# A change to a kernel

A Trainium2 kernel in raw Bass. Each change is traced through the code before it is run; then its result is given, and at the end why.

## The inputs

From the reference program:

~~~python
kernel_name = 'mk_decoder_preln_d2_seqx_r8_1dfb91'
~~~

The reference program's inputs, by name, type and shape:

~~~text
x: float32 [8, 128, 128]
ctx_1024: float32 [8, 128, 128]
mask_Bx1xSxS2_ik1: int32 [8, 1, 128, 128]
L0_attn_W_in: float32 [128, 128]
L0_attn_W_val: float32 [128, 128]
L0_attn_W_q: float32 [128, 128]
L0_attn_W_mix: float32 [4, 128]
L0_attn_W_rout: float32 [128, 128]
L0_attn_W_up: float32 [128, 128]
L0_attn_W_gate: float32 [128, 128]
L0_attn_W_down: float32 [128, 128]
L0_attn_logit_decay: float32 [4, 32]
L0_attn_initial_state: float32 [4, 32]
L0_xattn_Wq: float32 [128, 128]
L0_xattn_bq: float32 [128]
L0_xattn_Wk: float32 [128, 128]
L0_xattn_bk: float32 [128]
L0_xattn_Wv: float32 [128, 128]
L0_xattn_bv: float32 [128]
L0_xattn_Wo: float32 [128, 128]
L0_xattn_bo: float32 [128]
L0_ffn_router_w: float32 [16, 128]
L0_ffn_bias: float32 [16]
L0_ffn_gate_w: float32 [16, 128, 128]
L0_ffn_up_w: float32 [16, 128, 128]
L0_ffn_down_w: float32 [16, 128, 128]
L0_ffn_sh_gate_w: float32 [128, 256]
L0_ffn_sh_up_w: float32 [128, 256]
L0_ffn_sh_down_w: float32 [256, 128]
L1_attn_lt_w_in: float32 [384, 128]
L1_attn_lt_b_in: float32 [384]
L1_attn_lt_w_out: float32 [128, 128]
L1_attn_lt_b_out: float32 [128]
L1_attn_st_w_in: float32 [384, 128]
L1_attn_st_b_in: float32 [384]
L1_attn_st_w_out: float32 [128, 128]
L1_attn_st_b_out: float32 [128]
L1_attn_protos: float32 [8, 128]
L1_attn_fus_w: float32 [128, 256]
L1_attn_fus_b: float32 [128]
L1_ffn_centroids: float32 [8, 128]
L1_ffn_W1: float32 [8, 128, 512]
L1_ffn_b1: float32 [8, 512]
L1_ffn_W2: float32 [8, 512, 128]
L1_ffn_b2: float32 [8, 128]
~~~

## The kernel

This version passes the check below. Parts that the changes do not touch are left out, as marked.

~~~python
from contextlib import ExitStack
import concourse.bass as bass
from concourse import mybir
F32 = mybir.dt.float32
F16 = mybir.dt.float16
BF16 = mybir.dt.bfloat16
I32 = mybir.dt.int32
ALU = mybir.AluOpType
ACT = mybir.ActivationFunctionType
X = mybir.AxisListType.X
B, S, D = 8, 128, 128
H, HD = 16, 8
G, J = 4, 4
SLOT = 32
SPLIT_ROWS = 24
BITS = 6
# ... lines 17 to 23 left out
HALF = 4
# ... lines 25 to 30 left out
        self.kind, self.i, self.n, self.norm = kind, i, n, norm
def one(ap):
    return ap.rearrange("p a n -> p (a n)")
def program(nc, A, out):
    ctx = ExitStack()
    with ctx:
        def sb(name, shape, dt=F32):
            return ctx.enter_context(nc.sbuf_tensor(name, shape, dt))
# ... lines 39 to 42 left out
        x_all = sb("x_all", [128, B, D])
        xn = sb("xn", [128, B, D])
        xnT_all = sb("xnT_all", [128, B * S])
        xnT = sb("xnT", [128, 2 * S])
        stats = sb("stats", [128, B, 6])
        mv = sb("mv", [128, B, 2])
        ln_var = sb("ln_var", [128, HALF])
        minus_half = sb("minus_half", [128, HALF])
        rstd = sb("rstd", [128, B])
        ident = sb("ident", [128, 128])
        ident_h = sb("ident_h", [128, 128], F16)
        ident_b = sb("ident_b", [128, 128], BF16)
        ones_f = sb("ones_f", [128, 128], F16)
        ones_h = sb("ones_h", [2, 128], F16)
        rope = sb("rope", [128, 512])
        small = sb("small", [128, 24 + 2 * BITS * SEGS])
        wa = sb("wa", [128, 7 * D + NS])
        decay_in = sb("decay_in", [128, 2])
        wb = sb("wb", [128, 6 * D])
        wd = sb("wd", [128, 10 * D + SEGS])
        bias_in = sb("bias_in", [2, 2176])
        bias_hi = sb("bias_hi", [2, 2176], F16)
        bias = sb("bias", [2, 2176], F16)
        lt_bo = sb("lt_bo", [128, 1])
        r_w = sb("r_w", [128, E0 + E1])
        r_bias = sb("r_bias", [128, E0])
        b2_sb = sb("b2_sb", [E1, D])
        wg = sb("wg", [128, B * S])
        cand = sb("cand", [128, B * S])
        local_gate = sb("local_gate", [128, B * S])
        states = sb("states", [128, B * S])
# ... lines 74 to 80 stand in the diff
        qkv = sb("qkv", [128, 2, 3 * D])
        rope_c = sb("rope_c", [128, 2, 2 * D])
        rope_s = sb("rope_s", [128, 2, 2 * D])
        q_stack = sb("q_stack", [128, 2, H * SLOT], F16)
        k_stack = sb("k_stack", [128, 2, H * SLOT], F16)
# ... lines 86 to 92 stand in the diff
        p_hi = sb("p_hi", [128, 2, 2, 1024], F16)
        p_lo = sb("p_lo", [128, 2, 2, 1024], F16)
        weighted_sb = sb("weighted_sb", [128, 2, 2, S])
        num_sum = sb("num_sum", [128, 2, 2, S])
        inv_sum = sb("inv_sum", [128, 2, S])
        aoT = sb("aoT", [128, 3, 2, S])
        longT = sb("longT", [128, 2, S])
        short = sb("short", [128, 2, D])
        shortT = sb("shortT", [128, 2, S])
        lone = sb("lone", [128, 2, 2, 2])
        lone_x = sb("lone_x", [128, 2, 2, D])
        seg_m = sb("seg_m", [128, 2, 4])
        seg_c = sb("seg_c", [128, 2, SEGS])
        onehot = sb("onehot", [128, 2, SEGS], F16)
        seg_cnt = sb("seg_cnt", [128, 2, SEGS])
        seg_code = sb("seg_code", [128, 2, 2 * BITS, SEGS])
        seg_bits = sb("seg_bits", [128, 2, 2 * BITS])
        masked = sb("masked", [128, 2, S])
        mask_any = sb("mask_any", [128, 2, 2])
        mask_b = sb("mask_b", [128, 2, 2, S], BF16)
        rstd_any = sb("rstd_any", [128, HALF])
        sg = sb("sg", [128, B, E0])
        sg_b = sb("sg_b", [128, B, E0])
        pairs = sb("pairs", [128, B * 4, 6])
        grp = sb("grp", [128, B, 4])
        cmp_a = sb("cmp_a", [128, B * 4, 4])
        cmp_b = sb("cmp_b", [128, B * 4, 4])
        g_rank = sb("g_rank", [128, B, 4])
        g_sel = sb("g_sel", [128, B, 4])
        g_out = sb("g_out", [128, B, 4])
        ranked = sb("ranked", [128, B, E0 + PAD])
# ... lines 124 to 132 left out
        gatesT = sb("gatesT", [E1, B * S])
        xT_hi = sb("xT_hi", [128, B * S], F16)
        xT_lo = sb("xT_lo", [128, B * S], F16)
        w0 = sb("w0", [128, DEPTH, 3 * 128])
        w0_hi = sb("w0_hi", [128, DEPTH, 3 * 128], F16)
        w0_lo = sb("w0_lo", [128, DEPTH, 3 * 128], F16)
        silu_h = sb("silu_h", [128, DEPTH, 512])
        gated = sb("gated", [128, DEPTH, 512])
        gated_hi = sb("gated_hi", [128, DEPTH, 512], F16)
        gated_lo = sb("gated_lo", [128, DEPTH, 512], F16)
        w1 = sb("w1", [128, 2, 2 * 512 + FC1])
        w1_hi = sb("w1_hi", [128, 2, 2 * 512], F16)
        w1_lo = sb("w1_lo", [128, 2, 2 * 512], F16)
# ... lines 146 to 148 left out
        bk7h = bk7[:, :].bitcast(F16)
# ... lines 150 to 171 left out
        u_hi, u_lo, u_stack_ps, u_qkT, u_s, u_max, u_mhi, u_m, u_qm_ps, u_qmT = (
            sem("u_" + n) for n in ("hi", "lo", "stack_ps", "qkT", "s", "max", "mhi", "m", "qm_ps", "qmT"))
        u_st, u_exp, u_vpad, u_av, u_avs, u_rsum, u_norm = (
# ... lines 175 to 196 left out
        KIND = {"cross": 0, "long": 0, "segment": 1, "given": 2}
# ... lines 198 to 205 left out
        def given(j):
            return Pair("given", j, UNITS_D + 2 * B + 2 * j, B // 2 + j)
        def slot_of(p):
            return 2 if p.kind == "given" and p.i % 2 == 0 else 0
# ... lines 210 to 219 left out
        def parts(p, s):
            if p.kind == "given":
                return xn[:, slot_of(p) + s, :], ctx_tok[:, p.i % 2, s, :], ctx_tok[:, p.i % 2, s, :]
            return qkv[:, s, 0:D], qkv[:, s, D:2 * D], qkv[:, s, 2 * D:]
# ... lines 224 to 229 left out
        def attention_de(stage):
            n = B // 2
            order = [pair(j) for j in range(n) for pair in (long, segment)] + [given(j) for j in range(n)]
# ... lines 233 to 246 left out
        def _(sp):
            for h in range(2):
                half = slice(HALF * h, HALF * (h + 1))
                sp.dma_start(x_all[:, half, :], A["x"][half].rearrange("b s d -> s b d")).then_inc(ld_x[h], 16)
# ... lines 251 to 267 left out
            def move_weighted(n):
# ... lines 269 to 272 left out
                for half in range(2):
                    sp.dma_start(num_sum[64 * half:64 * half + 64, s, :, :], weighted_sb[:, s, half, :])\
# ... lines 275 to 290 left out
            for n in range(UNITS_D, given(0).n):
                move_weighted(n)
            for i in range(2, B // 2):
                sp.wait_ge(u_vpad, given(i - 2).n + 2)
                sp.wait_ge(e_any, 3 * (i - 2) + 1)
                load_pair(i)
                for n in range(given(i - 2).n, given(i - 1).n):
                    move_weighted(n)
            for n in range(given(B // 2 - 2).n, given(B // 2 - 1).n + 2):
# ... lines 300 to 310 left out
        def _(pool):
# ... lines 312 to 328 left out
            pool.memset(k_seg[:, :, :].rearrange("p s (h c) -> p s h c", c=SLOT)[:, :, :, 30:32], MAX_SCALE)
# ... lines 330 to 339 left out
            pool.memset(k_stack[:, :, :].rearrange("p s (h c) -> p s h c", c=SLOT)[:, :, :, 24:26], MAX_SCALE)\
# ... lines 341 to 349 left out
            heads = lambda a: a.rearrange("p (h c) -> p h c", c=HD)
            def copy_values(p, s):
# ... lines 352 to 355 left out
                elif p.kind == "given":
# ... lines 357 to 362 left out
                pool.tensor_copy(own(s, 0), heads(v)).then_inc(u_vpad, 1)
            def split_high(p, s):
# ... lines 365 to 369 left out
                twice = lambda a: heads(a).unsqueeze(2).to_broadcast([128, H, 2, HD])
                if p.kind == "cross":
                    pool.wait_ge(rope_m, n + 1)
                elif p.kind == "given":
# ... lines 374 to 377 left out
                if n >= 2:
                    back = 2 if p.kind == "cross" or p.kind == "given" and p.i or n < UNITS_D + 2 else 4
# ... lines 380 to 382 left out
            def segment_rows(p):
                pool.wait_ge(d_bits_m, p.i + 1)
                for k, stack in enumerate((q_seg, k_seg)):
                    for s in range(2):
                        row = stack[:, s, :].rearrange("p (h c) -> p h c", c=SLOT)[:, :, SPLIT_ROWS:SPLIT_ROWS + BITS]
# ... lines 388 to 390 left out
            def split_low(r, s):
                q_all, k_all, _ = stacks_of(r)
                qq, kk, _ = parts(r, s)
                qs = q_all[:, s, :].rearrange("p (h c) -> p h c", c=SLOT)
                ks = k_all[:, s, :].rearrange("p (h c) -> p h c", c=SLOT)
                pool.wait_ge(u_hi, r.n + s + 1)
                pool.tensor_tensor(qs[:, :, 16:24], heads(qq), qs[:, :, 0:8], ALU.subtract)
                pool.tensor_tensor(ks[:, :, 8:16], heads(kk), ks[:, :, 0:8], ALU.subtract).then_inc(u_lo, 1)
            def stage(r, p, q, nxt=None, late=None, ahead=None, last=None):
# ... lines 400 to 410 left out
                if nxt and nxt.kind != "given":
# ... lines 412 to 415 left out
                if nxt and nxt.kind == "given":
# ... lines 417 to 423 left out
                if r and r.kind == "given" and r.i >= 2:
# ... lines 425 to 455 left out
        def _(act):
            def evac_xT(dst, src, count):
                act.wait_ge(xnT_ps, count)
                act.activation(dst, src, ACT.Copy).then_inc(xnT_sb, 1)
            def evac_parts(ffn, h):
                t, bank = slice(h * 512, (h + 1) * 512), (bk5, bk6)[h][:, :]
                evac_xT(xnT_all[:, t], bank, XT_OF[ffn] + h + 1)
                act.activation(xT_hi[:, t], bank, ACT.Copy).then_inc(x_hi, 1)
# ... lines 464 to 473 left out
            for k, (dst, banks) in enumerate(((cand, (bank_c, bank_d)), (local_gate, (bk4[:, :], bk5[:, :])))):
                for h in range(2):
                    act.wait_ge(a_proj, 3 + 2 * k + h)
                    act.activation(dst[:, h * 512:(h + 1) * 512], banks[h], ACT.Silu).then_inc(a_silu, 1)
            for h in range(2):
                act.wait_ge(a_qs, h + 1)
                act.activation(wg[:, h * 512:(h + 1) * 512], wg[:, h * 512:(h + 1) * 512], ACT.Silu)\
                   .then_inc(a_rs, 1)
            def weights_high(e, count, slot):
                act.wait_ge(ld_w0[slot], 16 * count)
                if not (isinstance(e, int) and e < DEPTH):
                    act.wait_ge(c_y, 2 * e - 4 if not isinstance(e, int) else
                                1 + max(n for n in range(2 * E0ALL) if place(n)[0] == e - DEPTH))
                act.activation(w0_hi[:, slot, :], w0[:, slot, :], ACT.Copy).then_inc(c_whi, 1)
            def weights1_high(e, count, slot):
                act.wait_ge(ld_w1[slot], 16 * count)
                if not (isinstance(e, int) and e < 2):
                    act.wait_ge(f_y, 2 * e - 2)
                act.activation(w1_hi[:, slot, :], w1[:, slot, 0:1024], ACT.Copy).then_inc(f_whi, 1)
            def exp(n, half):
                act.wait_ge(u_st, 2 * n + 2 - half)
                act.activation(probs[:, n % 2, half, :], sc[half][:, :], ACT.Exp, scale=HD ** -0.5).then_inc(u_exp, 1)
            def values_in(r, s):
                if r.n >= 2:
                    act.wait_ge(u_vpad, r.n - 1 + s)
                act.wait_ge(v_ps, r.n + s + 1)
                act.activation(qkv[:, s, 2 * D:], bk6[:, 384:512], ACT.Copy).then_inc(v_sb, 1)
            def inputs(r, s):
                act.wait_ge(u_vpad, r.n - 1 + s)
                act.wait_ge(qk_ps, r.n + s + 1)
# ... lines 504 to 510 stand in the diff
                   .then_inc(u_qmT, 1)
            def weighted_out(n, s):
                act.wait_ge(u_av, n + 1)
                if n >= 2:
                    act.wait_ge(u_moved[s], 32 * (n // 2))
                act.activation(weighted_sb[:, s, :, :], WEIGHTED.rearrange("p (h q) -> p h q", h=2), ACT.Copy)\
                   .then_inc(u_avs, 1)
            def stage(r, p, q, nxt=None, late=None, ahead=None, last=None):
                if q:
                    weighted_out(q.n, 0)
                    exp(q.n + 1, 1)
                if late:
                    act.wait_ge(d_short_ps, late.i + 1)
                    act.activation(longT[:, :, :].rearrange("p s t -> p (s t)"), bk4[:, 0:256], ACT.Identity,
# ... lines 525 to 536 stand in the diff
                    stacks_m(p.n, 0)
                if q:
                    weighted_out(q.n + 1, 1)
                if p:
                    exp(p.n, 1)
                if late:
# ... lines 543 to 554 stand in the diff
                        inputs(r, 1)
                if p:
                    stacks_m(p.n + 1, 1)
                if r and r.kind == "cross" and r.i:
                    weights_high(r.i - 1, 1, r.i - 1)
                if r and r.kind == "given" and r.i >= 2:
                    weights1_high(r.i - 2, 1, r.i - 2)
                if ahead:
                    evac_parts(ahead, 0)
                if last:
                    router_exp(last, 0)
            def router_exp(ffn, h):
                some = sg[:, HALF * h:HALF * (h + 1), 0:{LN_C: E0, LN_F: E1}[ffn]]
                act.wait_ge(r_low, ROUTED[ffn] + h + 1)
                act.activation(some, some, ACT.Exp, scale=-1.0).then_inc(r_exp, 1)
            attention_b(stage)
            def silu(n, k):
                act.wait_ge(c_gu, n + 1)
                act.activation(silu_h[:, k % DEPTH, :], GATE[k % DEPTH], ACT.Silu).then_inc(c_silu, 1)
            def gated_high(n, k):
                act.wait_ge(c_act, n + 1)
                act.activation(gated_hi[:, k % DEPTH, :], gated[:, k % DEPTH, :], ACT.Copy).then_inc(c_ghi, 1)
            silu(0, 0)
            silu(1, 1)
            gated_high(0, 0)
            gated_high(1, 1)
            evac_parts(LN_C, 1)
            silu(2, 2)
            gated_high(2, 2)
            silu(3, 3)
            router_exp(LN_C, 1)
# ... lines 586 to 607 left out
            def hidden_high(n, k):
                for fc in range(2, FC1):
                    act.wait_ge(f_gelu, 4 * n + fc + 1)
                    act.activation(hid_hi[:, k % 2, fc, :], hid[:, k % 2, fc, :], ACT.Copy).then_inc(f_hi_a, 1)
            for k in range(4):
# ... lines 613 to 619 left out
                if k == 2:
                    for h in range(2):
                        act.wait_ge(gT_ps, h + 1)
                        act.activation(gatesT[:, h * 512:(h + 1) * 512], (bk6, bk7)[h][0:E1, :], ACT.Copy)\
# ... lines 624 to 636 left out
        def _(pe):
# ... lines 638 to 644 left out
            def run_ahead(count):
                for _ in range(count):
                    pe.matmul(bk7[:, :].rearrange("p (g q) -> p g q", g=G), ones_f[:, :],
                              ones_f[:, :].unsqueeze(1).to_broadcast([128, G, S]), start=True, stop=True)
# ... lines 649 to 656 left out
            W = {name: wa[:, k * D:(k + 1) * D] for k, name in
                 enumerate(("in", "val", "gate", "q", "up", "rout", "down"))}
            pe.wait_ge(xnT_sb, 2)
            for b in range(B):
                mm = pe.matmul(bk6[:, NS * b:NS * b + NS], xnT_all[:, b * S:(b + 1) * S], wa[:, 7 * D:],
# ... lines 662 to 670 left out
            for b in range(B):
                mm = pe.transpose((bk6, bk7)[b // HALF][:, b % HALF * 128:b % HALF * 128 + 128],
                                  mix_rep[:, b, :], ident[:, :])
# ... lines 674 to 679 left out
            def stack_T(p, s):
# ... lines 681 to 687 left out
                for g in range(G):
                    pe.transpose(bk7h[:, g * 128:(g + 1) * 128], q_all[:, s, g * 128:(g + 1) * 128], ident_h[:, :])
                for g in range(G):
                    mm = pe.transpose(bk7h[:, 512 + g * 128:640 + g * 128], k_all[:, s, g * 128:(g + 1) * 128],
                                      ident_h[:, :])
                mm.then_inc(u_stack_ps, 1)
            def mask_pass(dst, mask, swap):
                wide = dst.rearrange("p (g q) -> p g q", g=G)
                if swap:
                    pe.matmul(wide, mask, ident_b[:, :].unsqueeze(1).to_broadcast([128, G, S]), start=True, stop=True)
                else:
                    pe.matmul(wide, ident_b[:, :], mask.unsqueeze(1).to_broadcast([128, G, S]), start=True, stop=True)
            def heads(p, s, half, rows, stationary, moving, swap):
                mask = p.kind == "given"
                if mask:
                    for jj in range(2):
                        mask_pass(sc[half][:, jj * 512:(jj + 1) * 512], mask_b[:, p.i % 2, s, :], swap)
                for g in range(G):
                    for jj in range(2):
                        r = slice(32 * (2 * half + jj), 32 * (2 * half + jj) + rows)
                        mm = pe.matmul(sc[half][:, jj * 512 + g * 128:jj * 512 + (g + 1) * 128],
                                       stationary(r, g), moving(r, g), start=not mask, stop=True,
                                       skip_group_check=mask)
                return mm
            def scores(p, s, half):
                n = p.n + s
                rows = SPLIT_ROWS + BITS if p.kind == "segment" else SPLIT_ROWS
                pe.wait_ge(u_qkT, n + 1)
                if n == 0 and half == 0:
                    pe.wait_ge(x_done, 2)
                if p.kind == "given":
                    pe.wait_ge(e_mask, p.i + 1)
                if half == 0 and n >= 2:
# ... lines 721 to 734 stand in the diff
                pe.wait_ge(u_m, n + 1)
                if following:
                    pe.wait_ge(u_qkT, n + 2)
                for g in range(G):
                    mm = pe.transpose(bk7h[:, g * 128:(g + 1) * 128], q_all[:, s, g * 128:(g + 1) * 128],
                                      ident_h[:, :])
                mm.then_inc(u_qm_ps, 1)
            def weigh(n, s, half, r):
                if half == 1:
                    pe.wait_ge(u_vpad, n + 1)
                    if n >= 1:
                        pe.wait_ge(u_avs, n)
                    if r and r.kind == "cross":
                        pe.wait_ge(v_sb, r.n + 2 - s)
                pe.wait_ge(u_exp, 2 * n + 2 - half)
                for jj in range(2):
                    for g in range(G):
                        c = slice((jj * G + g) * 128, (jj * G + g + 1) * 128)
                        mm = pe.matmul(WEIGHTED[32 * g:32 * g + 32, 128 * half:128 * half + 128],
                                       v_pad[:, s, 2 * g + half, 32 * jj:32 * jj + 32], probs[:, s, half, c],
                                       start=jj == 0, stop=jj == 1)
                if half == 0:
                    mm.then_inc(u_av, 1)
            def read_out(h):
                pe.wait_ge(a_silu, 3 + h)
                pe.wait_ge(a_upg, h + 1)
                pe.wait_ge(a_read, h + 1)
                for b in range(HALF):
                    t = slice(h * 512 + b * 128, h * 512 + b * 128 + 128)
                    dst = (bk4, sc[0])[h][:, b * 128:(b + 1) * 128]
# ... lines 765 to 767 left out
            def keep_busy(bank, count):
                for _ in range(count):
                    pe.matmul(bank.rearrange("p (g q) -> p g q", g=G), ident_h[:, :],
                              ident_h[:, :].unsqueeze(1).to_broadcast([128, G, S]), start=True, stop=True)
# ... lines 772 to 780 left out
            def inputs(r, s, q):
                if r.kind == "cross":
# ... lines 783 to 789 left out
                    for k, lhs in enumerate((xnT[:, s * S:(s + 1) * S], context)):
                        mm = pe.matmul(out_q[:, :, k, :], lhs,
                                       wb[:, 2 * k * D:2 * (k + 1) * D].rearrange("p (a c) -> p a c", a=2),
# ... lines 793 to 799 left out
                    pe.matmul(bk6[:, 384:512], context, wb[:, 4 * D:5 * D], start=False, stop=True,
                              skip_group_check=True).then_inc(v_ps, 1)
                elif r.kind in ("long", "segment"):
# ... lines 803 to 809 left out
                    pe.matmul(bk5[:, 0:384], xnT[:, s * S:(s + 1) * S], wd[:, at * D:(at + 3) * D],
                              start=False, stop=True, skip_group_check=True).then_inc(qk_ps, 1)
                    if s == (1 if r.i else 0) and r.kind == "long":
# ... lines 813 to 817 left out
                        for k in range(2):
                            mm = pe.matmul(bk4[:, 384 + 8 * k:392 + 8 * k], xnT[:, k * S:(k + 1) * S], wd[:, 10 * D:],
# ... lines 820 to 829 left out
            def output(q, s):
                dst = bk4[:, 256 + 128 * s:384 + 128 * s]
                pe.wait_ge(u_norm, q.n + 1 + s)
                if q.kind == "given":
# ... lines 834 to 840 left out
                if q.kind == "cross":
# ... lines 842 to 844 left out
                    mm = pe.matmul(dst, aoT[:, 0, s, :], wb[:, 5 * D:], start=False, stop=True, skip_group_check=True)
                    if s == 1:
                        mm.then_inc(o_ps, 1)
            def late_projection(late, r, s):
                pe.wait_ge(u_norm, late.n + 1 + s)
                if s == 0:
# ... lines 851 to 853 left out
                    pe.matmul(bk4[:, 0:256], wd[:, 6 * D:7 * D], aoT[:, 0, :, :].rearrange("p s t -> p (s t)"),
# ... lines 855 to 857 left out
                mm = pe.matmul(dst, aoT[:, 1, s, :], wd[:, 7 * D:8 * D], start=False, stop=True, skip_group_check=True)
# ... lines 859 to 866 left out
            def late_fusion(late, r):
# ... lines 868 to 870 left out
                for s in range(2):
                    dst = bk4[:, 256 + 128 * s:384 + 128 * s]
                    add_bias(dst, B_FUS, 128)
                    pe.matmul(dst, longT[:, s, :], wd[:, 8 * D:9 * D], start=False, stop=False,
                              skip_group_check=True)
                    mm = pe.matmul(dst, shortT[:, s, :], wd[:, 9 * D:10 * D], start=False, stop=True,
                                   skip_group_check=True)
                mm.then_inc(o_ps, 1)
            def logits(ffn, h):
# ... lines 880 to 884 left out
                    else:
                        pe.wait_ge(x_end, B // 2 - 1)
                for k in range(HALF):
                    b = HALF * h + k
                    mm = pe.matmul(bank[:, width * k:width * (k + 1)], xnT_all[:, b * S:(b + 1) * S], weights,
                                   start=True, stop=True)
                mm.then_inc(r_ps, 1)
            def gate_up(e, n, k):
                slot, h = k // 2 % DEPTH, k % 2
                if isinstance(n, int):
                    e, h = place(n)
                    slot = e % DEPTH
                if h == 0:
                    pe.wait_ge(c_wlo, e + 1)
                t = slice(h * 512, (h + 1) * 512)
                for bank, c in ((GATE[k % DEPTH], slice(0, 128)), (UP[k % DEPTH], slice(128, 256))):
                    pe.matmul(bank, w0_hi[:, slot, c], xT_hi[:, t], start=True, stop=False)
                    pe.matmul(bank, w0_lo[:, slot, c], xT_hi[:, t], start=False, stop=False)
                    mm = pe.matmul(bank, w0_hi[:, slot, c], xT_lo[:, t], start=False, stop=True)
                mm.then_inc(c_gu, 1)
            def hidden(e, n, k, chunks=range(FC1)):
                slot, h = k // 2, k % 2
                if h == 0:
                    pe.wait_ge(f_wlo, e + 1)
                t = slice(h * 512, (h + 1) * 512)
                for fc in chunks:
                    if not (isinstance(n, int) and n == 0):
                        pe.wait_ge(f_gelu, 4 * n - 3 + fc)
                    bank, c = (bank_a, bank_b, bank_c, bank_d)[fc], slice(fc * 128, (fc + 1) * 128)
                    pe.matmul(bank, w1_hi[:, slot, c], xT_hi[:, t], start=True, stop=False)
# ... lines 915 to 922 stand in the diff
                    scores_T(q, 1, 1, p)
                if p:
                    stack_T(p, 1)
                if r and r.kind == "long" and not p:
                    keep_busy(bank_d, 7)
                if r and r.kind in ("cross", "long"):
# ... lines 929 to 942 stand in the diff
                        segments(r)
                if q:
# ... lines 945 to 954 stand in the diff
                if r and r.kind == "cross" and not p:
                    read_out(1)
                    keep_busy(bank_d, 2)
                if r and r.kind == "long" and not p:
                    keep_busy(bank_d, 10)
                if r:
                    stack_T(r, 0)
                if late:
                    late_transposes(late)
                if q and q.kind == "segment":
                    late_projection(q, r, 0)
# ... lines 966 to 973 stand in the diff
                    pe.wait_ge(x_lo, X_HI[last] + 1)
                    if last == LN_C:
                        gate_up(0, 0, 0)
                    else:
                        hidden(0, 0, 0, range(2))
                    pe.wait_ge(r_low, ROUTED[last] + 1)
# ... lines 980 to 985 stand in the diff
                if q and q.kind == "segment":
                    late_projection(q, r, 1)
                elif q and q.kind == "cross":
                    if last:
                        output(q, 0)
                    output(q, 1)
                elif q and q.kind == "given":
                    output(q, 0)
                    output(q, 1)
                if ahead:
                    transposes(bk5[:, :], XN_OF[ahead], 4, at=4)
            read_out(0)
            pe.wait_ge(ready, 4)
            pe.wait_ge(made, 2)
            pe.wait_ge(ld_wb, 7 * 16)
            pe.wait_ge(a_silu, 4)
            keep_busy(bk5[:, :], 18)
            attention_b(stage)
            def down(n, k):
                slot = place(n)[0] % DEPTH if isinstance(n, int) else k // 2 % DEPTH
                pe.wait_ge(c_ghi, n + 1)
                pe.wait_ge(c_glo, n + 1)
                shared = isinstance(n, int) and n < 4
                bank = (bk4, bk5)[place(n)[1] if shared else k % 2]
                if shared and n == 2:
                    pe.wait_ge(r_low, ROUTED[LN_C] + 2)
                if not shared:
                    pe.wait_ge(c_acc, 2 if isinstance(n, int) and n == 4 else n - 1)
                for b in range(HALF):
                    t = slice(b * 128, (b + 1) * 128)
# ... lines 1016 to 1101 left out
        def _(dve):
# ... lines 1103 to 1142 left out
            for b in range(B):
                op = dve.tensor_copy(mix_rep[:, b, :].rearrange("p (n c) -> p n c", n=NS),
                                     mix_e[:, b, :].unsqueeze(2).to_broadcast([128, NS, D // NS]))
# ... lines 1146 to 1157 left out
            def scan(h):
                dve.wait_ge(a_upd, h + 1)
                for b in range(HALF * h, HALF * (h + 1)):
                    tb = slice(b * S, (b + 1) * S)
                    op = dve.tensor_tensor_scan(states[:, tb], decay[:, 0:1].to_broadcast([128, S]), cand[:, tb],
# ... lines 1163 to 1189 left out
            def maxima(p, s, half):
                n, (q_all, _, top) = p.n + s, stacks_of(p)
                dve.wait_ge(u_s, 2 * n + half + 1)
                dve.tensor_reduce(smax[:, s, 8 * half:8 * half + 8],
                                  sc[half][:, :].rearrange("p (h k) -> p h k", k=S), X, ALU.max).then_inc(u_max, 1)
                if half == 0:
                    return
                slots = q_all[:, s, :].rearrange("p (g j c) -> p g j c", g=G, c=SLOT)
# ... lines 1198 to 1203 left out
            def normalise(q, s):
# ... lines 1205 to 1207 left out
                if s == 0 and q.i:
                    free = {"cross": (o_ps, q.i), "long": (d_short_ps, q.i), "segment": (d_short_ps, q.i),
                            "given": (given_ps, q.i)}[q.kind]
# ... lines 1211 to 1214 left out
            def rotate(p, s):
# ... lines 1216 to 1222 left out
                dve.tensor_tensor(qkv[:, s, 0:2 * D], rope_c[:, s, :], rope_s[:, s, :], ALU.add).then_inc(rope_m, 1)
# ... lines 1224 to 1241 left out
                for s in range(2):
                    op = dve.tensor_tensor(seg_code[:, s, :, :], code,
                                           onehot[:, s:s + 1, :].to_broadcast([128, 2 * BITS, SEGS]), ALU.mult)
                op.then_inc(d_lx, 1)
                dve.wait_ge(d_lx, 9 * i + 5)
                dve.tensor_reduce(seg_bits[:, :, :].rearrange("p s c -> p (s c)"),
                                  seg_code[:, :, :, :].rearrange("p s c e -> p (s c) e"), X, ALU.add).then_inc(d_bits_m, 1)
            def counts(p):
                i = p.i
                in_each = bk4[:, 400:416].rearrange("p (s e) -> p s e", s=2)
                dve.wait_ge(d_cnt_ps, i + 1)
                dve.tensor_tensor(seg_cnt[:, :, :], in_each, onehot[:, :, :], ALU.mult).then_inc(d_lx, 1)
                dve.wait_ge(d_lx, 9 * i + 6)
                dve.tensor_reduce(seg_m[:, :, 2], seg_cnt[:, :, :], X, ALU.add).then_inc(d_lx, 1)
            def alone(p):
                i = p.i
                dve.wait_ge(d_lx, 9 * i + 7)
                dve.tensor_scalar(lone[:, i % 2, :, 0], seg_m[:, :, 2], 1.0, None, ALU.is_equal)
                dve.tensor_scalar(lone[:, i % 2, :, 1], seg_m[:, :, 2], 1.0, None, ALU.not_equal).then_inc(d_lx, 1)
                dve.wait_ge(d_lx, 9 * i + 8)
                for s in range(2):
                    op = dve.tensor_scalar(lone_x[:, i % 2, s, :], xn[:, s, :], lone[:, i % 2, s, 0:1], None, ALU.mult)
                op.then_inc(d_lx, 1)
            def masks_given(p):
                i = p.i
                dve.wait_ge(ld_mask[i % 2], 16 * (i // 2) + 16)
                if i:
                    dve.wait_ge(e_mask, i)
                dve.tensor_scalar(masked[:, :, :], mask_in[:, i % 2, :, :], 0, None, ALU.is_equal).then_inc(e_any, 1)
                dve.wait_ge(e_any, 3 * i + 1)
# ... lines 1272 to 1279 stand in the diff
                                           ALU.mult)
                op.then_inc(e_mask, 1)
            def outputs(q):
                at = bk4[:, 256:512].rearrange("p (s d) -> p s d", s=2)
                if q.kind == "cross":
                    dve.wait_ge(o_ps, q.i + 1)
                    dve.tensor_tensor(both(q.i), at, both(q.i), ALU.add).then_inc(x_done, 1)
                elif q.kind == "given":
                    dve.wait_ge(given_ps, q.i + 1)
                    for s in range(2):
                        xs = x_all[:, 2 * q.i + s, :].rearrange("p (g h c) -> p h g c", g=G, h=2)
                        op = dve.tensor_tensor(xs, at[:, s, :].rearrange("p (h g c) -> p h g c", g=G, h=2), xs, ALU.add)
                    op.then_inc(x_end, 1)
                elif q.kind == "segment":
                    dve.wait_ge(o_ps, OUT_B + q.i + 1)
                    dve.tensor_tensor(both(q.i), at, both(q.i), ALU.add).then_inc(x_done, 1)
            def short_rows(q):
                dve.wait_ge(d_long, q.i + 1)
                for s in range(2):
                    op = dve.scalar_tensor_tensor(short[:, s, :], bk4[:, 256 + 128 * s:384 + 128 * s],
                                                  lone[:, q.i % 2, s, 1:2], lone_x[:, q.i % 2, s, :], ALU.mult,
                                                  ALU.add)
                op.then_inc(d_short, 1)
            def low_part(ffn, h):
                t = slice(h * 512, (h + 1) * 512)
                dve.wait_ge(x_hi, X_HI[ffn] + h + 1)
                dve.tensor_tensor(xT_lo[:, t], xnT_all[:, t], xT_hi[:, t], ALU.subtract).then_inc(x_lo, 1)
            def both(i):
                return x_all[:, 2 * i:2 * i + 2, :]
            chain = [0]
# ... lines 1310 to 1315 left out
            def top(k, values, rest, width, h):
                half = range(HALF * h, HALF * (h + 1))
                for b in half:
# ... lines 1319 to 1321 left out
                for b in half:
# ... lines 1323 to 1356 left out
            def route_select(h):
# ... lines 1358 to 1362 left out
                scores = sg_b[:, of_half(h), :].rearrange("p b (g c) -> p b g c", c=4)
                r4 = ranked[:, of_half(h), 0:E0].rearrange("p b (g c) -> p b g c", c=4)
                link(dve.tensor_tensor(r4, scores, wide(sel), ALU.mult))
# ... lines 1366 to 1390 left out
            def stage(r, p, q, nxt=None, late=None, ahead=None, last=None):
                if p:
                    maxima(p, 0, 0)
                if r and r.kind == "given":
                    dve.wait_ge(e_q, r.i + 1)
                    norm_apply(2 * r.i, 2, LN_D + r.norm, at=slot_of(r), scale=rstd_any)
                if p:
                    maxima(p, 0, 1)
                if r and r.kind == "cross":
                    rotate(r, 0)
                if r and r.kind == "cross" and not p:
                    add_read(1)
                    dve.wait_ge(x_done, 2)
                if r and r.kind == "segment":
                    counts(r)
                if q:
                    normalise(q, 0)
                if late:
                    short_rows(late)
                if nxt and nxt.kind != "given":
                    norm_stats(2 * nxt.i, 2, (LN_B if nxt.kind == "cross" else LN_D) + nxt.norm)
                if ahead:
                    if ahead == LN_C:
                        dve.wait_ge(x_done, 4)
                    else:
                        dve.wait_ge(x_end, 2)
                    norm_stats(0, 4, ahead, at=4)
                if last:
                    low_part(last, 0)
                    clamp(last, 0)
                if last == LN_F:
                    route1_scores(0)
                if p:
                    maxima(p, 1, 0)
                if last == LN_C:
# ... lines 1426 to 1431 stand in the diff
                    inputs_segment(segment(r.i))
                if q:
                    normalise(q, 1)
                if last == LN_C:
                    route_pairs(0)
                if last == LN_F:
# ... lines 1438 to 1445 stand in the diff
                    masks_given(nxt)
                    dve.wait_ge(x_done, OUT_D + nxt.i + 1)
                    norm_stats(2 * nxt.i, 2, LN_D + nxt.norm, at=slot_of(nxt))
                if r and r.kind == "segment":
                    alone(r)
                if nxt and nxt.kind != "given":
                    if r and r.kind == "segment":
                        dve.wait_ge(d_lx, 9 * r.i + 9)
                    norm_apply(2 * nxt.i, 2, (LN_B if nxt.kind == "cross" else LN_D) + nxt.norm)
                if q and q.kind in ("cross", "given"):
                    outputs(q)
                if last:
                    if last == LN_C:
                        dve.wait_ge(x_done, 5)
                    else:
                        dve.wait_ge(x_end, 3)
                    early_stats(4, 2)
            dve.wait_ge(ready, 4)
            dve.wait_ge(made, 2)
            dve.wait_ge(ld_wb, 7 * 16)
            attention_b(stage)
            dve.wait_ge(x_done, 2 + B // 2)
            def add_experts(y, done, weights, e, n, k, h, before):
                dve.wait_ge(y, n + 1)
                if before is not None:
                    dve.wait_ge(done, before + 1)
                for b in range(HALF):
                    bb = HALF * h + b
                    w = weights[:, e, bb:bb + 1] if isinstance(e, int) else one(weights[:, bass.ds(e, 1), bb:bb + 1])
                    op = dve.scalar_tensor_tensor(x_all[:, bb, :], (bk4, bk5)[k % 2][:, b * 128:(b + 1) * 128], w,
# ... lines 1476 to 1570 left out
def kernel(**inputs):
# ... lines 1572 to 1578 left out
    feature = np.arange(D)
    partner = feature // HD * HD + (feature + HD // 2) % HD
    inv = 1.0 / 10000.0 ** (np.arange(0, HD, 2, dtype=np.float32) / np.float32(HD))
    angle = np.arange(S, dtype=np.float32)[:, None] * np.tile(inv.astype(np.float32), 2 * H)[None, :]
# ... lines 1583 to 1586 left out
    rows = lambda w: w.reshape(G, 2, 2 * HD, D).transpose(1, 0, 2, 3).reshape(D, D)
    pairs = lambda t: np.ascontiguousarray(t.reshape(B // 2, 2, 128, 128).transpose(0, 2, 1, 3))
    gate = np.concatenate([a[R0 + "sh_gate_w"].reshape(D, 2, 128).transpose(1, 0, 2), a[R0 + "gate_w"]])
    up = np.concatenate([a[R0 + "sh_up_w"].reshape(D, 2, 128).transpose(1, 0, 2), a[R0 + "up_w"]])
    down = np.concatenate([a[R0 + "sh_down_w"].reshape(2, 128, D), a[R0 + "down_w"]])
    fus = T(L1 + "fus_w")
    arrays = {
# ... lines 1594 to 1603 left out
        "wb": np.concatenate([T(X0 + "Wq"), T(X0 + "Wq")[:, partner], T(X0 + "Wk"), T(X0 + "Wk")[:, partner],
                              T(X0 + "Wv"), rows(T(X0 + "Wo"))], axis=1),
        "rope": np.concatenate([cos, cos, sin, sin], axis=1),
        "wd": np.concatenate([T(L1 + "lt_w_in"), T(L1 + "st_w_in"), rows(T(L1 + "lt_w_out")), rows(T(L1 + "st_w_out")),
                              fus[:D], fus[D:], T(L1 + "protos")], axis=1),
# ... lines 1609 to 1616 left out
        "w1": np.concatenate([a[R1 + "W1"], a[R1 + "W2"].reshape(E1, FC1, 128, D).transpose(0, 2, 1, 3)
                              .reshape(E1, 128, FC1 * D), a[R1 + "b1"].reshape(E1, FC1, 128).transpose(0, 2, 1)], axis=2),
# ... lines 1619 to 1625 left out
    out = nc.dram_tensor("out", (B, S, D), F32, kind="ExternalOutput").ap()
    program(nc, args, out)
    return run(nc, [feed], core_ids=[0]).results[0]["out"]
~~~

## The check

Each version is built for the chip and then run in the instruction-level simulator with its race detector on. The run must end, and the outputs must be finite and agree with the reference within bounds. A version can fail by a data race, a semaphore race, a deadlock, NaN or inf, wrong values, a read of memory that it has not written, or a refusal by the build. The simulator fills memory that was never written with NaN and refuses most reads of bytes that still belong to an earlier tile.

## Change 1, to the kernel above

~~~diff
--- before.py
+++ after.py
@@ -74,7 +74,6 @@
         decay = sb("decay", [128, 1])
         mix_m = sb("mix_m", [128, B])
         mix_e = sb("mix_e", [128, B, NS])
-        mix_rep = sb("mix_rep", [128, B, D])
         ctxT = sb("ctxT", [128, 2, 2, S])
         ctx_tok = sb("ctx_tok", [128, 2, 2, D])
         mask_in = sb("mask_in", [128, 2, 2, S], I32)
@@ -86,7 +85,8 @@
         q_seg = sb("q_seg", [128, 2, H * SLOT], F16)
         k_seg = sb("k_seg", [128, 2, H * SLOT], F16)
         v_pad = sb("v_pad", [128, 2, 2 * G, 96])
-        qkT = sb("qkT", [128, 2, 8, S], F16)
+        qkT = sb("qkT", [128, 3, 8, S], F16)
+        mix_rep = qkT[:, 0:2, :, :].rearrange("p s a b -> p (s a b)").bitcast(F32).rearrange("p (b d) -> p b d", b=B)
         qmT = sb("qmT", [128, 2, G, S], F16)
         smax = sb("smax", [128, 2, H])
         probs = sb("probs", [128, 2, 2, 1024])
@@ -504,7 +504,7 @@
                 act.activation(qkv[:, s, :], bk5[:, 0:384], ACT.Copy).then_inc(qkv_sb, 1)
             def stacks(n, s):
                 act.wait_ge(u_stack_ps, n + 1)
-                act.activation(qkT[:, s, :, :].rearrange("p a b -> p (a b)"), bk7h, ACT.Copy).then_inc(u_qkT, 1)
+                act.activation(qkT[:, n % 3, :, :].rearrange("p a b -> p (a b)"), bk7h, ACT.Copy).then_inc(u_qkT, 1)
             def stacks_m(n, s):
                 act.wait_ge(u_qm_ps, n + 1)
                 act.activation(qmT[:, s, :, :].rearrange("p a b -> p (a b)"), bk7h[:, 0:512], ACT.Copy)\
@@ -525,12 +525,12 @@
                                    bias=lt_bo[:, 0:1]).then_inc(d_long, 1)
                 if r and r.kind in ("cross", "long"):
                     evac_xT(xnT[:, :], rows_of(r), (XT_B if r.kind == "cross" else XT_D) + r.i + 1)
+                if p:
+                    stacks(p.n + 1, 1)
                 if q:
                     exp(q.n + 1, 0)
                 if r and r.kind == "cross":
                     values_in(r, 0)
-                if p:
-                    stacks(p.n + 1, 1)
                 if r and r.kind in ("long", "segment"):
                     inputs(r, 0)
                 if p:
@@ -543,12 +543,15 @@
                     act.wait_ge(d_shT_ps, late.i + 1)
                     act.activation(shortT[:, :, :].rearrange("p s t -> p (s t)"), bk4[:, 0:256], ACT.Copy)\
                        .then_inc(d_shT, 1)
+                if r and p:
+                    stacks(r.n, 0)
                 if p:
                     exp(p.n, 0)
                 if r:
                     if r.kind == "cross" and p:
                         values_in(r, 1)
-                    stacks(r.n, 0)
+                    if not p:
+                        stacks(r.n, 0)
                     if r.kind == "cross" and not p:
                         values_in(r, 1)
                     if r.kind in ("long", "segment"):
@@ -721,14 +724,14 @@
                     pe.wait_ge(u_exp, 2 * n - 2)
                 if half == 1 and n >= 1:
                     pe.wait_ge(u_exp, 2 * n - 1)
-                heads(p, s, half, rows, lambda r, g: qkT[r, s, g, :], lambda r, g: qkT[r, s, 4 + g, :],
+                heads(p, s, half, rows, lambda r, g: qkT[r, n % 3, g, :], lambda r, g: qkT[r, n % 3, 4 + g, :],
                       False).then_inc(u_s, 1)
             def scores_T(q, s, half, more):
                 n = q.n + s
                 pe.wait_ge(u_qmT, n + 1)
                 if half == 0 and more:
                     pe.wait_ge(u_max, 2 * n + 3)
-                heads(q, s, half, SLOT, lambda r, g: qkT[r, s, 4 + g, :], lambda r, g: qmT[r, s, g, :],
+                heads(q, s, half, SLOT, lambda r, g: qkT[r, n % 3, 4 + g, :], lambda r, g: qmT[r, s, g, :],
                       True).then_inc(u_st, 1)
             def stack_maxima(p, s, following):
                 n, q_all = p.n + s, stacks_of(p)[0]
@@ -915,8 +918,6 @@
                     pe.matmul(bank, w1_lo[:, slot, c], xT_hi[:, t], start=False, stop=False)
                     pe.matmul(bank, w1_hi[:, slot, c], xT_lo[:, t], start=False, stop=True).then_inc(f_h, 1)
             def stage(r, p, q, nxt=None, late=None, ahead=None, last=None):
-                if p:
-                    scores(p, 0, 0)
                 if p and not q:
                     keep_busy(bank_d, 7)
                 if q:
@@ -929,14 +930,14 @@
                     normed(r)
                 if r and not p:
                     keep_busy(bank_d, 2)
+                if p:
+                    scores(p, 0, 1)
                 if q:
                     scores_T(q, 1, 0, p)
                 if last:
                     logits(last, 0)
                     pe.wait_ge(x_hi, X_HI[last] + 1)
                     keep_busy(bk5[:, :], 4)
-                if p:
-                    scores(p, 0, 1)
                 if r:
                     inputs(r, 0, q)
                     if r.kind == "segment":
@@ -945,10 +946,10 @@
                     weigh(q.n + 1, 1, 1, r)
                 if p:
                     stack_maxima(p, 0, True)
+                    scores(p, 1, 0)
                 if q:
                     weigh(q.n + 1, 1, 0, r)
                 if p:
-                    scores(p, 1, 0)
                     scores_T(p, 0, 1, True)
                 if ahead:
                     keep_busy(bk5[:, :], 4)
@@ -966,8 +967,8 @@
                 elif q and q.kind == "cross" and not last:
                     output(q, 0)
                 if p:
+                    scores(p, 1, 1)
                     scores_T(p, 0, 0, True)
-                    scores(p, 1, 1)
                 if r:
                     inputs(r, 1, q)
                 if last:
@@ -980,6 +981,9 @@
                 if p:
                     weigh(p.n, 0, 1, r)
                     stack_maxima(p, 1, r)
+                if r:
+                    scores(r, 0, 0)
+                if p:
                     weigh(p.n, 0, 0, r)
                 if late:
                     late_fusion(late, r)
@@ -1272,8 +1276,9 @@
                 dve.tensor_reduce(mask_any[:, :, 0], masked[:, :, :], X, ALU.min).then_inc(e_any, 1)
                 dve.wait_ge(e_any, 3 * i + 2)
                 dve.tensor_scalar(mask_any[:, :, 1], mask_any[:, :, 0], 0.0, None, ALU.is_equal).then_inc(e_any, 1)
-            def inputs_given(p):
+            def inputs_given(p, q):
                 i = p.i
+                dve.wait_ge(u_st, 2 * q.n + 4)
                 dve.wait_ge(e_any, 3 * i + 3)
                 for s in range(2):
                     op = dve.tensor_scalar(mask_b[:, i % 2, s, :], masked[:, s, :], mask_any[:, s, 1:2], -BIG, ALU.mult,
@@ -1426,6 +1431,8 @@
                     route_scores(0)
                 if p:
                     maxima(p, 1, 1)
+                if r and r.kind == "given":
+                    inputs_given(r, q)
                 if r and r.kind == "cross":
                     rotate(r, 1)
                 if r and r.kind == "long":
@@ -1438,8 +1445,6 @@
                     route1_weights(0)
                 if ahead:
                     norm_apply(0, 4, ahead, at=4)
-                if r and r.kind == "given":
-                    inputs_given(r)
                 if late:
                     outputs(late)
                 if nxt and nxt.kind == "given":
~~~

### Trace

1. The hunks in order.
 - `mix_rep` loses its own tensor.
 - `qkT` grows to 3 slots, and `mix_rep` becomes an F32 view of slots 0 and 1.
 - ACT `stacks` writes `qkT[:, n % 3]`.
 - ACT `stacks(p.n + 1, 1)` moves before `exp(q.n + 1, 0)`.
 - ACT `stacks(r.n, 0)` moves before `exp(p.n, 0)` when both r and p exist, else it stays put.
 - PE `scores` and `scores_T` read slot `n % 3`.
 - PE `scores(p, 0, 0)` leaves the stage start.
 - PE `scores(p, 0, 1)` now precedes `scores_T(q, 1, 0)`.
 - PE `scores(p, 1, 0)` precedes `weigh(q.n + 1, 1, 0)`.
 - PE `scores(p, 1, 1)` precedes `scores_T(p, 0, 0)`.
 - PE `scores(r, 0, 0)` is added after `stack_maxima(p, 1, r)`.
 - DVE `inputs_given` takes q, waits `u_st >= 2 * q.n + 4`, and moves up behind `maxima(p, 1, 1)`.

2. The view. Slots 0:2 hold 2·8·128·2 = 4096 bytes per partition, and `mix_rep` needs 8·128·4 = 4096. The slice is contiguous from offset 0 and a `qkT` row is 6144 bytes, so F32 alignment holds. Space falls by 2048 bytes per partition. DVE copies and PE fp32 transposes on SBUF are the same operand kinds as before.

3. Can ACT overwrite `mix_rep` before PE has read it? The first write is `stacks(0, 0)`, behind `act.wait_ge(u_stack_ps, 1)`. That count comes from `stack_T(r, 0)`, which PE issues after the `mix_rep` transposes. The Trainium skill (TensorE page) states that matmuls complete in program order. DVE's writes come before those transposes. The overlay is ordered.

4. Reuse of a `qkT` slot. `given(j)` starts at UNITS_D + 16 + 2j, and units advance by two per pair.
 - `stacks(r.n, 0)` with r.n = 4 (p.n = 2, q.n = 0) writes slot 1, last used by unit 1. Unit 1's last reader is `scores_T(q, 1, 0)`. PE issues it before `stack_T(r, 0)`, whose increment ACT awaits.
 - `stacks(p.n + 1, 1)`, unit 3, writes slot 0, last used by unit 0. Its last reader `scores_T(p, 0, 0)` was in the stage before, so it precedes `stack_T(p, 1)`.
 - Unit 24 writes slot 0 over unit 21, which is q.n + 1 there.
 With two slots, the earlier stacks would have hit unread data; three suffice because the overwritten unit is always three back.

5. Bank pair `sc[0]`, middle stage with q.n=2, p.n=4, r.n=6. The PE write order is scores 4, scores_T 3, scores 5, scores_T 4, scores 6.
 - scores_T 3 waits `u_max >= 9`, which is `maxima(p, 0, 0)`.
 - scores 5 waits `u_exp >= 8`, which is `exp(3, 0)`.
 - scores_T 4 waits `u_max >= 11`, which is `maxima(p, 1, 0)`.
 - scores 6 waits `u_exp >= 10`, which is `exp(4, 0)`.
 Every overwrite follows its reader.

6. Bank pair `sc[1]`: scores_T 3, scores 4, scores_T 4, scores 5. Scores 4 waits `u_exp >= 7`, the half-1 exp of unit 3. scores_T 4 waits `u_qmT >= 5`, which `stacks_m(4, 0)` raises from the stacked maxima, and those need the half-1 maxima of unit 4. Scores 5 waits `u_exp >= 9`, `exp(4, 1)`. The `u_s` order stays (n, 0), (n, 1), so `maxima`'s `2 * n + half + 1` still names the right score.

7. Does the new ACT order deadlock? `stacks(5, 1)` needs `stack_T(p, 1)`, which PE issues early in the stage. `exp(3, 0)` follows, then `stacks_m(4, 0)`. PE's scores 5 needs `u_qkT >= 6` and `u_exp >= 8`, both already reachable. `weighted_out(3, 1)` awaits `weigh(3, 1, 0)`, whose own exp wait is the one scores 5 had. `exp(4, 1)` needs scores_T(4, half 1), before `stack_T(r, 0)`. With late, ACT awaits `d_shT_ps`, and `late_transposes` stands before `scores(p, 1, 1)`. `stacks(6, 0)` then needs only `stack_T(r, 0)`, which precedes scores_T(4, half 0), so `exp(4, 0)` loses nothing. `values_in(r, 1)` awaits PE `inputs(r, 1)`, earlier than `weigh(p.n, 0, 1, r)`, which waits `v_sb`. No cycle appears.

8. Bank bk7. `stack_maxima(p, 0, True)` waits `u_qkT >= 6`, and `stack_maxima(p, 1, r)` waits `u_qkT >= 7`, the count of `stacks(6, 0)`. The increments remain in unit order. The waits inside `stack_T` are left out, but the relative order of PE writes and ACT reads of bk7 is unchanged.

9. First stage: r.n = 0, p and q None. `if r and p` skips, and `if not p: stacks(r.n, 0)` runs once. PE's `scores(r, 0, 0)` waits `u_qkT >= 1` and `x_done >= 2`. `read_out(1)`, which fills `sc[0]`, comes earlier on PE, and DVE's `add_read(1)` in this same stage supplies the count. In the next stage, `keep_busy(bank_d, 7)` follows live scores in `sc[0]`. Is bank_d inside it? The bank map is not printed; the passing version also issued this call right after `scores(p, 0, 0)` with no wait between, before `maxima` could be ordered, so an overlap would have raced or spoiled scores there.

10. First stage of the second attention: scores 8 comes one stage sooner, over banks that experts may have used, and its `u_exp >= 14` is stale. It still needs `u_qkT >= 9`. That chain passes through the normalised x, which needs expert results added by DVE. The prologue lines are left out, but ACT's own order, its gate reads before `stacks(8, 0)`, covers this.

11. Drain. With r None there is no added score; the previous stage scored the pair that is now p. In the final stage, `scores_T(q, 1, 0, None)` has no maxima wait; the earlier `weigh(p.n, 0, 0)` already waited for the exp that read `sc[0]`. Each pair is scored exactly four times.

12. Masks. `scores(r, 0, 0)` for given i waits `e_mask >= i + 1` before stage end. DVE now issues `inputs_given(r, q)` after `maxima(p, 1, 1)`, whose scores PE issued earlier. Slot i % 2 was last read by given(i-2), which is q, in `scores_T(q, 1, 0)`: count 2·(q.n+1)+2 = 2·q.n+4, exactly the new wait. For given(0), q is a long pair, so it is not None. `masks_given(nxt)` still follows and waits `e_mask >= nxt.i`, so `masked` is not overwritten early. `e_any >= 3 * i + 3` was met in the stage before.

13. Closure names. Inside `heads` the lambda's r is the row slice, while n comes from `scores` or `scores_T`, as intended. `qmT` keeps s: its rewrite for unit 4 by `stacks_m(4, 0)` follows `stack_maxima(p, 0)`, behind unit 2's readers on PE.

14. Weighing. The riskiest access is `scores(r, 0, 0)` writing `sc[0]` at stage end; `pe.wait_ge(u_exp, 2 * n - 2)` closes it. The early `stacks(r.n, 0)` is closed by `n % 3` with the `u_stack_ps` wait. Remaining doubt lies in the unseen waits of `stack_T` and Pool. The forecast is a pass.

Verdict before the run: it passes the check (chance of passing: 87 in 100).

### Result

The version passed the check. It also gave the right result on a Trainium2 chip.

## Why change 1 passed

A near version failed with a data race:

~~~text
RaceCondition: Single-core race (core 0)
WRITE(qkT) without proper synchronization with prior op READ(qkT) which is PE instruction #190, but this WRITE is only synchronized with PE instructions through #181.
Prior Instruction I-2045 :  PE Matmult wait:S[u_max]>=3 out=[dt.float32@sc0_set:[[1024, 128], [1, 128]]] in=[dt.float16@qmT_set:[[1024, 32], [1, 128]], dt.float16@qkT_set+512:[[2048, 32], [1, 128]]] start_tensor_calc=True stop_tensor_calc=True tile_size=(32, 128) tile_position=(0, 0) 
[cut]
~~~

From that version to this one:

~~~diff
--- before.py
+++ after.py
@@ -75,5 +75,4 @@
         mix_m = sb("mix_m", [128, B])
         mix_e = sb("mix_e", [128, B, NS])
-        mix_rep = sb("mix_rep", [128, B, D])
         ctxT = sb("ctxT", [128, 2, 2, S])
         ctx_tok = sb("ctx_tok", [128, 2, 2, D])
@@ -87,5 +86,6 @@
         k_seg = sb("k_seg", [128, 2, H * SLOT], F16)
         v_pad = sb("v_pad", [128, 2, 2 * G, 96])
-        qkT = sb("qkT", [128, 2, 8, S], F16)
+        qkT = sb("qkT", [128, 3, 8, S], F16)
+        mix_rep = qkT[:, 0:2, :, :].rearrange("p s a b -> p (s a b)").bitcast(F32).rearrange("p (b d) -> p b d", b=B)
         qmT = sb("qmT", [128, 2, G, S], F16)
         smax = sb("smax", [128, 2, H])
@@ -505,5 +505,5 @@
             def stacks(n, s):
                 act.wait_ge(u_stack_ps, n + 1)
-                act.activation(qkT[:, s, :, :].rearrange("p a b -> p (a b)"), bk7h, ACT.Copy).then_inc(u_qkT, 1)
+                act.activation(qkT[:, n % 3, :, :].rearrange("p a b -> p (a b)"), bk7h, ACT.Copy).then_inc(u_qkT, 1)
             def stacks_m(n, s):
                 act.wait_ge(u_qm_ps, n + 1)
@@ -725,5 +725,5 @@
                 if half == 1 and n >= 1:
                     pe.wait_ge(u_exp, 2 * n - 1)
-                heads(p, s, half, rows, lambda r, g: qkT[r, s, g, :], lambda r, g: qkT[r, s, 4 + g, :],
+                heads(p, s, half, rows, lambda r, g: qkT[r, n % 3, g, :], lambda r, g: qkT[r, n % 3, 4 + g, :],
                       False).then_inc(u_s, 1)
             def scores_T(q, s, half, more):
@@ -732,5 +732,5 @@
                 if half == 0 and more:
                     pe.wait_ge(u_max, 2 * n + 3)
-                heads(q, s, half, SLOT, lambda r, g: qkT[r, s, 4 + g, :], lambda r, g: qmT[r, s, g, :],
+                heads(q, s, half, SLOT, lambda r, g: qkT[r, n % 3, 4 + g, :], lambda r, g: qmT[r, s, g, :],
                       True).then_inc(u_st, 1)
             def stack_maxima(p, s, following):
~~~

The easiest break is ACT's early `stacks(r.n, 0)`. It now runs before `exp(p.n, 0)`, and its only wait is `u_stack_ps >= n + 1`. PE raises that count in `stack_T(r, 0)`, which it issues before `scores_T(p, 0, 0, True)`. PE therefore still has to read the keys of unit p.n when ACT copies in unit r.n. What keeps this right is `qkT[:, n % 3, ...]` in the writer and both readers: r.n = p.n + 2 never shares a slot with p.n. The unit it does overwrite, r.n - 3 = q.n + 1, was last read by `scores_T(q, 1, 0, p)`, ahead of `stack_T(r, 0)` on PE.

The near version kept two slots indexed by `s`. Its message shows a PE matmul that waits for `u_max>=3`, writes `sc0` and reads `qkT_set+512` with a row of 2048. That is `scores_T` of unit 0, half 0, reading slot 0 from index 4. The write is not named; it is likely `stacks(2, 0)`, ordered with PE only through `stack_T`.

With the older order, `exp(p.n, 0)` came first on ACT, and its wait `u_st >= 2 * n + 2` covered that read. The rule comes from the code and the message: a rewrite on another engine needs a wait that covers the last reader.

The trace in hindsight. The forecast was right. Step 4 decided it: it places each overwritten unit three back and says two slots "would have hit unread data", which is the near version's race.



Step 10 rests on left-out lines: "scores 8" and `u_exp >= 14` take UNITS_D as 8, which is not printed, and the expert prologue is unseen. Step 9 leans on the unprinted map of `bank_d` and on the body of `add_read`. Steps 3 and 8 rest partly on the missing parts of `stack_T` and of the `mix_rep` prologue. The pass settles these doubts for the simulator. The chip run shows a right result there too.

To carry over. When a copy into a rotating buffer is moved ahead of another instruction on its engine, check whether that instruction's wait was what covered the slot's last reader. If it was, count how many units back the overwritten slot now lies, and find the wait that covers its last read.
